# A change to a kernel

A Trainium2 kernel in raw Bass. Each change is traced through the code before it is run; then its result is given, and at the end why.

## The inputs

The reference program's inputs, by name, type and shape:

~~~text
x: float32 [4, 512, 512]
ctx_2048: float32 [4, 512, 512]
mask_1x1xSxS2_fc1: float32 [1, 1, 512, 512]
mask_Bx1xSxS2_ff1: float32 [4, 1, 512, 512]
mask_BxS2_bf1: bool [4, 512]
L0_xattn_ln1_s: float32 [512]
L0_xattn_ln1_b: float32 [512]
L0_xattn_w_qkv: float32 [512, 1536]
L0_xattn_b_qkv: float32 [1536]
L0_xattn_w_ao: float32 [512, 512]
L0_xattn_b_ao: float32 [512]
L0_xattn_ln2_s: float32 [512]
L0_xattn_ln2_b: float32 [512]
L0_xattn_w_q: float32 [512, 512]
L0_xattn_b_q: float32 [512]
L0_xattn_w_kv: float32 [512, 1024]
L0_xattn_b_kv: float32 [1024]
L0_xattn_w_co: float32 [512, 512]
L0_xattn_b_co: float32 [512]
L0_xattn_ln3_s: float32 [512]
L0_xattn_ln3_b: float32 [512]
L0_xattn_w1: float32 [512, 2048]
L0_xattn_b1: float32 [2048]
L0_xattn_w2: float32 [2048, 512]
L0_xattn_b2: float32 [512]
L1_xattn_ln1_w: float32 [512]
L1_xattn_ln1_b: float32 [512]
L1_xattn_q_w: float32 [512, 512]
L1_xattn_q_b: float32 [512]
L1_xattn_k_w: float32 [512, 512]
L1_xattn_k_b: float32 [512]
L1_xattn_v_w: float32 [512, 512]
L1_xattn_v_b: float32 [512]
L1_xattn_cproj_w: float32 [512, 512]
L1_xattn_cproj_b: float32 [512]
L1_xattn_ln2_w: float32 [512]
L1_xattn_ln2_b: float32 [512]
L1_xattn_fc_w: float32 [512, 2048]
L1_xattn_fc_b: float32 [2048]
L1_xattn_proj_w: float32 [2048, 512]
L1_xattn_proj_b: float32 [512]
~~~

## The kernel

This version passes the check below. Parts that the changes do not touch are left out, as marked.

~~~python
import concourse.bass as bass
from concourse import mybir
from contextlib import ExitStack
P = 128
B, S, D = 4, 512, 512
HEADS, HD = 16, 32
HID = 4 * D
KT = D // P
TT = S // P
G = P // HD
NG = HEADS // G
EPS = 1e-5
SCALE = HD ** -0.5
MASKED = 1.7014118346046923e38
QUADS = NG * TT
ITEMS = QUADS * G
UP = HID // 2 // P
SLOTS = 4
RAW = 4
XIN = 6
PROBS = 2 * G
KINDS = ["self", "cross", "mlp", "keys", "mlp"]
UNITS = len(KINDS) * B
OPENS, ENDS = (0, 3 * B), (2 * B - 1, 4 * B - 1)
CHAINS = (range(0, 2 * B), range(3 * B, 4 * B))
SETS = 13
ROLE_ORDER = [[2, 1, 0, 3] if i == 1 else [0, 1, 2, 3] for i in range(SETS)]
HELD = [[0, 1, 2, 3]] * 2 + [[2, 1, 0, 3]] * 6 + [[0, 1, 2, 3]] * 5
EARLY = 5
LOW_ON_DVE = [(0, 0), (0, 1), (0, 3), (7, 2), (7, 3)] + [(i, slot) for i in (1, 2, 8) for slot in (2, 1, 0)] + [(1, 3)] + [(i, slot) for i in (3, 4, 5, 6, 9, 10, 11, 12) for slot in (2, 3)]
TURN_AT = UP + 3
OUT_AT = 6
RING = 3
CTX_AT = {2: -1, 10: 0, 13: 1, 14: 2}
def attends(u):
    return KINDS[u // B] != "mlp"
def splits(job):
    return job[0] in "qk" and KINDS[job[1] // B] == "keys"
def body_of(u):
    return u if u < 2 * B else u - B
def unit_of(body):
    return body if body < 2 * B else body + B
def mlp_of(u):
    return u - 2 * B if u < 3 * B else u - 3 * B
def half_of(u, part):
    return (u + part) % 2
def set_of(u, part=0):
    return [0, 1, 2 + u % B + part, 7, 8 + u % B + part][u // B]
def y_buffer(u):
    kind = KINDS[u // B]
    return (u + 1) % 2 if kind == "self" else u % 2 if kind == "mlp" else 0
def jobs_in(u, s):
    own = [("q", u, 1), ("k", u, 1), ("q", u, 2), ("k", u, 2), ("k", u, 3), ("q", u, 3)]
    if u in OPENS:
        if s < 2:
            return [("v", u, 2 * s), ("v", u, 2 * s + 1)]
        if s < 10:
            return [own[(0, 1, 4, 3, 2, 5)[s - 2]]] if s < 8 else []
    if s < OUT_AT:
        return [own[s]]
    if s < OUT_AT + TT:
        return [("o", u - 1, s - OUT_AT)]
    n = u + 1
    if u in ENDS:
        return [("u", n, s - 10)] if s < 10 + EARLY else []
    return [[("v", n, 0)], [("v", n, 1)], [("v", n, 2)], [("k", n, 0)], [("q", n, 0)], [("v", n, 3)]][s - 10]
def tile_in(u, s):
    n = u + 1
    if attends(n) and KINDS[n // B] != "self":
        return ("e", n, s - 5) if 5 <= s < 9 else ("l", n, s - 9) if 9 <= s < 13 else None
    first = 5 if u in ENDS else 6
    return ("l", n, s - first) if first <= s < first + TT else None
def row_tile_in(u, s):
    tile = tile_in(u, s)
    return tile if tile and tile[0] == "l" else None
def stats_in(u, s):
    n = u + 1
    if attends(n) and KINDS[n // B] != "self":
        return ("l", n, (5, 6, 9, 10).index(s)) if s in (5, 6, 9, 10) else None
    return row_tile_in(u, s + 2)
def highs_in(u, s):
    own = set_of(u)
    if u in OPENS:
        return [(own, 3, s - 2)] if 2 <= s < 2 + KT else []
    if u == B:
        return [(own, 3, s - 14)] if s >= 14 else []
    if u == B + 1:
        return [(own, 3, s + 2)] if s < 2 else []
    if u == B - 1 or u in ENDS:
        n = own + 1
        if 2 <= s < 2 + 3 * KT:
            return [(n, ROLE_ORDER[n][(s - 2) // KT], (s - 2) % KT)]
    return []
class Plan:
    def __init__(self):
        self.t_no, self.a_no, self.d_no, self.split_no = {}, {}, {}, {}
        self.x_no, self.ln_no = {}, {}
        self.bank_of, self.before = {}, {}
        on = [None] * 8
        def entry(key):
            self.t_no[key] = len(self.t_no)
        def tile(key):
            entry(key)
            self.x_no[key] = len(self.x_no)
            if key[0] == "l":
                self.ln_no[key] = len(self.ln_no)
        def job(key, bank):
            numbers = self.d_no if key[0] in "od" else self.a_no
            numbers[key] = len(numbers)
            if splits(key):
                self.split_no[key] = len(self.split_no)
            self.before[key] = on[bank]
            self.bank_of[key] = bank
            on[bank] = key
        def ups(u, first, end):
            for m in range(first, end):
                job(("u", u, m), m % 4)
                if u + 1 < UNITS and 0 <= m - TURN_AT < TT:
                    tile(("l", u + 1, m - TURN_AT))
        def downs(u, part):
            for t in range(TT):
                job(("d", u, part * TT + t), 7 - t % 2)
                if part and u == 3 * B - 1 and t < 2:
                    tile(("e", u + 1, 2 * t))
                    tile(("e", u + 1, 2 * t + 1))
        for t in range(TT):
            tile(("l", 0, t))
        for chain in CHAINS:
            job(("q", chain[0], 0), 0)
            job(("k", chain[0], 0), 1)
            for u in chain:
                for s in range(QUADS):
                    quad = QUADS * body_of(u) + s
                    opening = u in OPENS and s == 0
                    if not opening:
                        entry(("p", G * (quad - 1)))
                        entry(("p", G * (quad - 1) + 1))
                    if not opening:
                        entry(("p", G * (quad - 1) + 2))
                        entry(("p", G * (quad - 1) + 3))
                    if s % TT == 0 and not opening:
                        entry(("r", NG * body_of(u) + s // TT - 1))
                    if tile_in(u, s):
                        tile(tile_in(u, s))
                    for i, key in enumerate(jobs_in(u, s)):
                        job(key, 7 - i)
            u = chain[-1]
            end = QUADS * (body_of(u) + 1)
            for g in range(G):
                entry(("p", G * (end - 1) + g))
            entry(("r", NG * (body_of(u) + 1) - 1))
            ups(u + 1, EARLY, UP)
            for t in range(TT):
                job(("o", u, t), 7 - t % 2)
            for m in range(u + 1, u + 1 + B):
                if m > u + 1:
                    ups(m, 0, UP)
                downs(m, 0)
                ups(m, UP, 2 * UP)
                downs(m, 1)
        self.piece_no, self.low_no = {}, {}
        on_dve = on_pool = 0
        for i, order in enumerate(ROLE_ORDER):
            for slot in order:
                for kt in range(KT):
                    self.piece_no[i, slot, kt] = len(self.piece_no)
                    if (i, slot) in LOW_ON_DVE:
                        self.low_no[i, slot, kt] = ("dve", on_dve)
                        on_dve += 1
                    else:
                        self.low_no[i, slot, kt] = ("pool", on_pool)
                        on_pool += 1
        self.pieces = list(self.piece_no)
        self.bias_no = {}
        for u in range(UNITS):
            for t in range(TT):
                if not attends(u):
                    self.bias_no[u, t] = len(self.bias_no)
        self.mask_no = {(0, t): t for t in range(TT)}
        for u in range(B, 2 * B):
            for t in range(TT):
                self.mask_no[u, t] = len(self.mask_no)
        for u in range(3 * B, 4 * B):
            self.mask_no[u, 0] = len(self.mask_no)
class Unit:
    pass
def xattn_program(nc, ins, out):
    f32, f32r, u8 = mybir.dt.float32, mybir.dt.float32r, mybir.dt.uint8
    ACT = mybir.ActivationFunctionType
    ALU = mybir.AluOpType
    plan = Plan()
    t_no, a_no, d_no, x_no, ln_no, split_no = plan.t_no, plan.a_no, plan.d_no, plan.x_no, plan.ln_no, plan.split_no
    piece_no, low_no, pieces = plan.piece_no, plan.low_no, plan.pieces
    x_in = ins["x"].rearrange("b s d -> (b s) d")
    ctx_in = ins["ctx_2048"].rearrange("b s d -> (b s) d")
    out_rows = out.rearrange("b s d -> (b s) d")
    mask_shared = ins["mask_1x1xSxS2_fc1"].rearrange("a b q k -> (a b q) k")
    mask_batch = ins["mask_Bx1xSxS2_ff1"].rearrange("b a q k -> (b a q) k")
    mask_keys = ins["mask_BxS2_bf1"]
    resid = [nc.dram_tensor(f"resid{i}", (B * S, D), f32, kind="Internal").ap() for i in range(4)]
    L0, L1 = "L0_xattn_", "L1_xattn_"
    def cols(name, c):
        return lambda kt: ins[name][kt * P:(kt + 1) * P, c * D:(c + 1) * D]
    def rows(name, c):
        return lambda kt: ins[name][(c * KT + kt) * P:(c * KT + kt + 1) * P, :]
    def halves(up, down):
        pair = [[cols(up, 2 * h), cols(up, 2 * h + 1), rows(down, 2 * h), rows(down, 2 * h + 1)] for h in range(2)]
        return [pair[i % 2] for i in range(B + 1)]
    weights = [
        [cols(L0 + "w_qkv", 0), cols(L0 + "w_qkv", 1), cols(L0 + "w_qkv", 2), cols(L0 + "w_ao", 0)],
        [cols(L0 + "w_q", 0), cols(L0 + "w_kv", 0), cols(L0 + "w_kv", 1), cols(L0 + "w_co", 0)],
        *halves(L0 + "w1", L0 + "w2"),
        [cols(L1 + "q_w", 0), cols(L1 + "k_w", 0), cols(L1 + "v_w", 0), cols(L1 + "cproj_w", 0)],
        *halves(L1 + "fc_w", L1 + "proj_w"),
    ]
    norms = [("ln1_s", "ln1_b"), ("ln2_s", "ln2_b"), ("ln3_s", "ln3_b")]
    norms = [tuple(L0 + n for n in pair) for pair in norms]
    norms += [(L1 + "ln1_w", L1 + "ln1_b"), (L1 + "ln2_w", L1 + "ln2_b")]
    biases = {0: [(L0 + "b_qkv", 0), (L0 + "b_qkv", 4), (L0 + "b_qkv", 8)],
              1: [(L0 + "b_q", 0), (L0 + "b_kv", 0), (L0 + "b_kv", 4)],
              3: [(L1 + "q_b", 0), (L1 + "k_b", 0), (L1 + "v_b", 0)]}
    hidden_bias = {2: L0 + "b1", 4: L1 + "fc_b"}
    out_bias = [L0 + "b_ao", L0 + "b_co", L0 + "b2", L1 + "cproj_b", L1 + "proj_b"]
    source = [x_in] + resid
    result = resid + [out_rows]
    vec_at, vec_cols, vec_names = {}, 0, []
    for name in (list(norms[0]) + [biases[0][0][0]] + [n for pair in norms for n in pair] + [n for three in biases.values() for n, _ in three]
                 + [n for n in hidden_bias.values()]):
        if name not in vec_at:
            vec_at[name] = vec_cols
            vec_names.append(name)
            vec_cols += ins[name].shape[0] // P
    first_vecs = vec_names[0:3]
    first_cols = vec_at[vec_names[3]]
    ctx = ExitStack()
    with ctx:
        def sb(name, shape, dt=f32):
            return nc.alloc_sbuf_tensor(name, shape, dt)
        def sem(name):
            return ctx.enter_context(nc.semaphore(name))
        arena = (nc.sbuf_base + 31) // 32 * 32
        q32 = sb("q32", [P, NG, S])
        k32 = sb("k32", [P, NG, S])
        mask = sb("mask", [P, TT, S])
        maskadd = sb("maskadd", [P, TT, S])
        hT_hi = nc.alloc_sbuf_tensor_at("hT_hi", [P, UP, S], f32r, offset=arena)
        hT_lo = nc.alloc_sbuf_tensor_at("hT_lo", [P, UP, S], f32r, offset=arena + UP * S * 4)
        parts = [nc.alloc_sbuf_tensor_at(name, [P, RING, S], f32r, offset=arena + i * RING * S * 4)
                 for i, name in enumerate(("q_hi", "k_hi", "q_lo", "k_lo"))]
        qk_hi, qk_lo = parts[0:2], parts[2:4]
        w_hi = sb("w_hi", [P, SLOTS, KT, D], f32r)
        w_lo = sb("w_lo", [P, SLOTS, KT, D], f32r)
        w_raw = sb("w_raw", [P, RAW, D])
        xin = sb("xin", [P, XIN, D])
        yT_hi = [sb("yT_hi", [P, KT, S], f32r), sb("encT_hi", [P, KT, S], f32r)]
        yT_lo = [sb("yT_lo", [P, KT, S], f32r), sb("encT_lo", [P, KT, S], f32r)]
        v_sb = sb("v_sb", [P, 2, TT, D])
        probs = sb("probs", [P, PROBS, S])
        h32 = probs
# ... lines 260 to 270 left out
        stats = sb("stats", [P, XIN, 6])
        moments = sb("moments", [P, XIN, 2])
        rstd = sb("rstd", [P, XIN, 2])
        minus_half = sb("minus_half", [P, 1])
        rowmin = sb("rowmin", [P, ITEMS])
        rowsum = sb("rowsum", [P, ITEMS])
        rinv = sb("rinv", [P, TT * G])
        psum = ctx.enter_context(nc.psum_tensor("psum", [P, 8, S], f32))
        SCORE, TRANS, AV = 0, 4, 6
        const_done = sem("const_done")
        first_loaded = sem("first_loaded")
        vec_loaded = sem("vec_loaded")
        vec_turned = sem("vec_turned")
        vec_done = sem("vec_done")
        w_loaded = [sem(f"w_loaded{i}") for i in range(RAW)]
        qk_loaded = [sem(f"qk_loaded{i}") for i in range(KT)]
        first_hi_done = sem("first_hi_done")
        w_hi_done = sem("w_hi_done")
        w_lo_done = {"pool": sem("w_lo_pool"), "dve": sem("w_lo_dve")}
        bias_loaded = sem("bias_loaded")
        mask_loaded = [sem(f"mask_loaded{i}") for i in range(TT)]
        key_loaded = [sem(f"key_loaded{i}") for i in range(2)]
        mask_done = sem("mask_done")
        x_loaded = [sem(f"x_loaded{i}") for i in range(XIN)]
        ln_stats = sem("ln_stats")
        ln_mom = sem("ln_mom")
        ln_eps = sem("ln_eps")
        ln_rstd = sem("ln_rstd")
        ln_norm = sem("ln_norm")
        x_hi = sem("x_hi")
        x_lo = sem("x_lo")
        a_done = sem("a_done")
        a_free = sem("a_free")
        d_done = sem("d_done")
        d_free = sem("d_free")
        qk_lo_done = sem("qk_lo_done")
        s_done = sem("s_done")
        s_free = sem("s_free")
        rowmin_done = sem("rowmin_done")
        exp_done = sem("exp_done")
        t_done = sem("t_done")
        t_free = sem("t_free")
        av_done = sem("av_done")
        inv_done = sem("inv_done")
        spread_done = sem("spread_done")
        norm_done = sem("norm_done")
        ctx_hi = sem("ctx_hi")
        ctx_lo = sem("ctx_lo")
        early_done = sem("early_done")
        h_hi = sem("h_hi")
        h_lo = sem("h_lo")
        res_loaded = [sem(f"res_loaded{i}") for i in range(TT)]
        res_biased = sem("res_biased")
        body_biased = sem("body_biased")
        stored = [sem(f"stored{i}") for i in range(TT)]
        block = ctx.enter_context(nc.Block())
        def bank(i):
            return psum[:, i, :]
        def ring_at(u, j):
            return (NG * body_of(u) + j) % RING
        def dram_rows(t, u, tt):
            r = (u % B) * S + tt * P
            return t[r:r + P, :]
        def vec(name, c):
            return vecs[:, vec_at[name] + c:vec_at[name] + c + 1]
        def x_slot(key):
            return x_no[key] % XIN
        def staged(key):
            return xin[:, x_slot(key), :].rearrange("p (k q) -> p k q", q=P)
        def activations(key):
            which = y_buffer(key[1]) if key[0] == "l" else 1
            ts = slice(key[2] * P, (key[2] + 1) * P)
            return yT_hi[which][:, :, ts], yT_lo[which][:, :, ts]
        def emptied(key):
            what, u, _ = key
            if what == "e":
                if u == 3 * B:
                    return "u", u - 1, 2 * UP - 1
                return ("k", u - 1, 2 if u - 1 in OPENS else 3) if u > B else ("q", 2, 3)
            if KINDS[u // B] == "self":
                return ("q", u - 2, 3) if u >= 2 else None
            if u == 3 * B:
                return ("u", u - 2, 2 * UP - 1)
            if attends(u):
                return ("q", u - 1, 3)
            if attends(u - 1):
                return ("q", u - 1, 3)
            return ("k", u - 2, 3) if attends(u - 2) else ("u", u - 2, 2 * UP - 1)
        def replaced(i, role):
            u = {1: B - 1, 2: 2 * B - 1, 7: 3 * B - 1, 8: 4 * B - 1}.get(i, 2 * B + i - 3 if i < 7 else 4 * B + i - 9)
            role = HELD[i - 1].index(HELD[i][role])
            if attends(u):
                return [("q", u, 3), ("k", u, 3), ("v", u, 3), ("o", u, 3)][role]
            if i == 7:
                return [("u", u, UP + 3), ("u", u, 2 * UP - 1), ("d", u, 2 * TT - 1), ("d", u, 2 * TT - 1)][role]
            return [("u", u, 3), ("u", u, UP - 1), ("d", u, TT - 1), ("d", u, TT - 1)][role]
        def early(u, m):
            return u - 1 in ENDS and m < EARLY
        def held(i, role):
            return w_hi[:, HELD[i][role]], w_lo[:, HELD[i][role]]
        def wait_job(engine, key):
            if key[0] in "od":
                engine.wait_ge(d_done, d_no[key] + 1)
            else:
                engine.wait_ge(a_done, a_no[key] + 1)
        def wait_low(engine, piece):
            where, n = low_no[piece]
            engine.wait_ge(w_lo_done[where], n + 1)
        def raw_of(piece):
            n = piece_no[piece]
            return probs[:, n, :] if n < 2 * KT else w_raw[:, n % RAW, :]
        def raw_loaded(engine, piece):
            n = piece_no[piece]
            if n < 2 * KT:
                engine.wait_ge(qk_loaded[n // 2], 16)
            else:
                engine.wait_ge(w_loaded[n % RAW], 16 * (n // RAW - 2 * KT // RAW + 1))
        def fetch(engine, piece):
            i, slot, kt = piece
            n = piece_no[piece]
            if n >= 2 * KT + RAW:
                wait_low(engine, pieces[n - RAW])
            engine.dma_start(w_raw[:, n % RAW, :], weights[i][slot](kt)).then_inc(w_loaded[n % RAW], 16)
        def fetch_two(engine, i):
            slot, kt = divmod(2 * i, KT)
            two = ins[L0 + "w_qkv"][kt * P:(kt + 2) * P, slot * D:(slot + 1) * D].rearrange("(k p) d -> p k d", p=P)
            engine.dma_start(probs[:, 2 * i:2 * i + 2, :], two).then_inc(qk_loaded[i], 16)
        def slot_pieces(i, slot):
            return [(i, slot, kt) for kt in range(KT)]
        def next_pieces(u):
            i = set_of(u, 1)
            first, second = slot_pieces(i, 0) + slot_pieces(i, 1), slot_pieces(i, 2) + slot_pieces(i, 3)
            if u != 3 * B - 1:
                return first, second, [], []
            return first, second, slot_pieces(i + 1, 0) + slot_pieces(i + 1, 1), slot_pieces(i + 1, 2)
        @block.sync
        def _(sp):
            def load_tile(key):
                what, u, t = key
                n = x_no[key]
                if n >= XIN:
                    sp.wait_ge(x_lo, n - XIN + 1)
                if what == "e":
                    src = ctx_in
                else:
                    src = source[u // B]
                    if u >= B:
                        sp.wait_ge(stored[t], 16 * (u - B + 1))
                sp.dma_start(xin[:, n % XIN, :], dram_rows(src, u, t)).then_inc(x_loaded[n % XIN], 16)
            def load_res(u, t):
                if u:
                    sp.wait_ge(stored[t], 16 * u)
                sp.dma_start(res[:, t, :], dram_rows(source[u // B], u, t)).then_inc(res_loaded[t], 16)
            def store(what, u, t):
                sp.wait_ge(d_free, d_no[what, u, TT + t if what == "d" else t] + 1)
                sp.dma_start(dram_rows(result[u // B], u, t), res[:, t, :]).then_inc(stored[t], 16)
            def load_out_bias(phase):
                if phase and KINDS[phase - 1] == "mlp":
                    sp.wait_ge(res_biased, B * TT)
                elif phase:
                    sp.wait_ge(body_biased, B * TT * (phase if phase < 3 else 3))
                sp.dma_start(obias[:, :], ins[out_bias[phase]].rearrange("(a n) -> a n", a=1).broadcast_to([P, D]))\
                    .then_inc(bias_loaded, 16)
            def load_mask(u, qt):
                if u:
                    sp.wait_ge(s_free, QUADS * u - TT + qt + 1)
                    sp.wait_ge(mask_done, TT if u == B else plan.mask_no[u - 1, qt] + 1)
                sp.dma_start(mask[:, qt, :], dram_rows(mask_batch if u else mask_shared, u, qt)).then_inc(mask_loaded[qt], 16)
            def load_keys(u):
                if u >= 3 * B + 2:
                    sp.wait_ge(mask_done, plan.mask_no[u - 2, 0] + 1)
                sp.dma_start(mask_u8[:, u % 2, :], mask_keys[u % B:u % B + 1, :].broadcast_to([P, S]))\
                    .then_inc(key_loaded[u % 2], 16)
            def attention_slot(u, s):
                n = u + 1
                kind = KINDS[n // B]
                if u == B and s == 0:
                    load_out_bias(1)
                if kind in ("self", "mlp") and 1 <= s < 5:
                    load_tile(("l", n, s - 1))
                if attends(n) and kind != "self":
                    if 2 <= s < 4:
                        load_tile(("e", n, 2 * s - 4))
                        load_tile(("e", n, 2 * s - 3))
                    if 3 <= s < 5:
                        load_tile(("l", n, s - 3))
                    if 7 <= s < 9:
                        load_tile(("l", n, s - 5))
                if u not in OPENS and OUT_AT < s <= OUT_AT + TT:
                    store("o", u - 1, s - OUT_AT - 1)
                if s == 11:
                    for t in range(TT):
                        load_res(u, t)
                if KINDS[u // B] == "cross" and s == 0:
                    load_mask(u, TT - 1)
                if kind == "cross" and 13 <= s:
                    load_mask(n, s - 13)
                if kind == "keys" and s == 9:
                    load_keys(n)
                for piece in highs_in(u, s + 1) if s + 1 < QUADS else [] if u in ENDS else highs_in(u + 1, 0):
                    fetch(sp, piece)
                if u in ENDS and s == QUADS - 1:
                    for piece in slot_pieces(set_of(n), 3):
                        fetch(sp, piece)
            def turn_over(u):
                load_out_bias(u // B + 1)
                for t in range(TT):
                    store("o", u, t)
                    load_res(u + 1, t)
            def mlp_unit(u):
                first, second, late, later = next_pieces(u)
                if u - 1 not in ENDS:
                    for t in range(TT):
                        load_res(u, t)
                if u - 1 in ENDS:
                    sp.wait_ge(h_hi, 2 * UP * mlp_of(u) + EARLY)
                if u + 1 < UNITS:
                    for t in range(TT):
                        load_tile(("l", u + 1, t))
                if u == 3 * B - 1:
                    load_keys(u + 1)
                    load_tile(("e", u + 1, 0))
                    load_tile(("e", u + 1, 1))
                for piece in first + second + late[0:RAW]:
                    fetch(sp, piece)
                if u == 3 * B - 1:
                    load_out_bias(3)
                    load_tile(("e", u + 1, 2))
                    load_tile(("e", u + 1, 3))
                rest = late[RAW:] + later
                for t in range(TT):
                    store("d", u, t)
                    for piece in rest[2 * t:2 * t + 2]:
                        fetch(sp, piece)
            for t in range(TT):
                load_tile(("l", 0, t))
            for i in range(KT):
                fetch_two(sp, i)
            load_mask(0, 0)
            for piece in slot_pieces(0, 2):
                fetch(sp, piece)
            for name in vec_names[3:]:
                n = ins[name].shape[0] // P
                sp.dma_start(vec_rows[vec_at[name]:vec_at[name] + n, :], ins[name].rearrange("(t p) -> t p", p=P))\
                    .then_inc(vec_loaded, 16)
            for qt in range(1, TT):
                load_mask(0, qt)
            load_out_bias(0)
            for chain in CHAINS:
                for u in chain:
                    for s in range(QUADS):
                        attention_slot(u, s)
                turn_over(chain[-1])
                for u in range(chain[-1] + 1, chain[-1] + 1 + B):
                    mlp_unit(u)
            for t in range(TT):
                sp.wait_ge(stored[t], 16 * UNITS)
        @block.gpsimd
        def _(pool):
            nc.gpsimd.memset(ident[:, :], 0.0).then_inc(const_done, 1)
            nc.gpsimd.memset(minus_half[:, :], -0.5).then_inc(const_done, 1)
            pool.wait_ge(const_done, 2)
            nc.gpsimd.affine_select(out=ident[:, :], in_=ident[:, :], compare_op=ALU.not_equal, fill=1.0, base=0,
                                    pattern=[[-1, P]], channel_multiplier=1).then_inc(const_done, 1)
            def weight_low(piece):
                i, slot, kt = piece
                n = piece_no[piece]
                pool.wait_ge(w_hi_done, n - KT + 1)
                nc.gpsimd.tensor_tensor(w_lo[:, HELD[i][slot], kt, :], raw_of(piece), w_hi[:, HELD[i][slot], kt, :].bitcast(f32),
                                        ALU.subtract).then_inc(w_lo_done["pool"], 1)
            def first_high(kt):
                raw_loaded(pool, (0, 0, kt))
                nc.gpsimd.tensor_copy(w_hi[:, 0, kt, :], raw_of((0, 0, kt))).then_inc(first_hi_done, 1)
            def inverse_deviation(key):
                n, i = ln_no[key] + 1, x_slot(key)
                pool.wait_ge(ln_mom, n)
                nc.gpsimd.tensor_scalar(rstd[:, i, 0:1], moments[:, i, 1:2], EPS, None, ALU.add).then_inc(ln_eps, 1)
                pool.wait_ge(ln_eps, n)
                nc.gpsimd.tensor_tensor(rstd[:, i, 1:2], rstd[:, i, 0:1], minus_half[:, 0:1], ALU.pow).then_inc(ln_rstd, 1)
            def normalise_tile(key):
                n, i = ln_no[key] + 1, x_slot(key)
                inverse_deviation(key)
                pool.wait_ge(ln_rstd, n)
                nc.gpsimd.tensor_scalar(xin[:, i, :], xin[:, i, :], moments[:, i, 0:1], rstd[:, i, 1:2],
                                        ALU.subtract, ALU.mult).then_inc(ln_norm, 1)
            def tile_high(key):
                pool.wait_ge(t_free, t_no[key] + 1)
                before = emptied(key)
                if before:
                    wait_job(pool, before)
                nc.gpsimd.tensor_copy(activations(key)[0], staged(key)).then_inc(x_hi, 1)
            def spread(group):
                pool.wait_ge(inv_done, group + 1)
                if group:
                    pool.wait_ge(t_done, t_no["r", group - 1] + 1)
                nc.gpsimd.tensor_copy(rspread[:, :].rearrange("p (n d) -> p n d", d=HD),
                                      rinv[:, :].unsqueeze(2).broadcast_to([P, TT * G, HD])).then_inc(spread_done, 1)
            def bias_res(u, t):
                if (u % B, t) == (0, 0):
                    pool.wait_ge(bias_loaded, 16 * (u // B + 1))
                pool.wait_ge(res_loaded[t], 16 * (u + 1))
                nc.gpsimd.tensor_tensor(res[:, t, :], res[:, t, :], obias[:, :], ALU.add).then_inc(res_biased, 1)
            def mask_part(u, qt):
                pool.wait_ge(mask_loaded[qt], 16 * (u - B + 2 if u else 1))
                if u:
                    pool.wait_ge(rowmin_done, G * (QUADS * u - TT + qt + 1))
                nc.gpsimd.tensor_scalar(maskadd[:, qt, :], mask[:, qt, :], 1.0, -10000.0, ALU.subtract, ALU.mult)\
                    .then_inc(mask_done, 1)
            def keys_part(u):
                pool.wait_ge(key_loaded[u % 2], 16 * ((u - 3 * B) // 2 + 1))
                if u == 3 * B:
                    pool.wait_ge(d_done, d_no["d", u - 1, 2 * TT - 1] + 1)
                elif u >= 3 * B + 2:
                    pool.wait_ge(rowmin_done, ITEMS * body_of(u - 1))
                nc.gpsimd.tensor_scalar(maskadd[:, u % 2, :], mask_u8[:, u % 2, :], 1.0, MASKED, ALU.subtract, ALU.mult)\
                    .then_inc(mask_done, 1)
            def attention_slot(u, s):
                n = u + 1
                if tile_in(u, s - 1):
                    tile_high(tile_in(u, s - 1))
                if row_tile_in(u, s + 1):
                    normalise_tile(row_tile_in(u, s + 1))
                if s % TT == 0 and not (u in OPENS and s == 0):
                    spread(NG * body_of(u) + s // TT - 1)
                if KINDS[n // B] == "cross" and s >= 14:
                    mask_part(n, s - 14)
                if KINDS[u // B] == "cross" and s < 2:
                    mask_part(u, s + 2)
                if KINDS[n // B] == "keys" and s == 11:
                    keys_part(n)
            def turn_over(u):
                n = u + 1
                spread(NG * (body_of(u) + 1) - 1)
                for piece in slot_pieces(set_of(n), 3):
                    weight_low(piece)
                for t in range(TT):
                    bias_res(n, t)
            def mlp_unit(u):
                first, _, late, _ = next_pieces(u)
                if u - 1 not in ENDS:
                    for t in range(TT):
                        bias_res(u, t)
                for piece in first:
                    weight_low(piece)
                if u + 1 < UNITS:
                    for t in range(TT):
                        normalise_tile(("l", u + 1, t))
                    for t in range(TT):
                        tile_high(("l", u + 1, t))
                for i, piece in enumerate(late):
                    weight_low(piece)
                    if i in (2, 5):
                        tile_high(("e", u + 1, 2 * (i // 3)))
                        tile_high(("e", u + 1, 2 * (i // 3) + 1))
                if u == 3 * B - 1:
                    keys_part(u + 1)
            for t in range(TT):
                inverse_deviation(("l", 0, t))
            for t in range(TT):
                first_high(t)
                tile_high(("l", 0, t))
            mask_part(0, 0)
            for piece in slot_pieces(0, 2):
                weight_low(piece)
            for qt in range(1, TT):
                mask_part(0, qt)
            for chain in CHAINS:
                for u in chain:
# ... lines 639 to 644 left out
        def _(pe):
            mm = nc.tensor.matmul
            def three(dst, lhs, rhs, first, last):
                mm(dst, lhs[0], rhs[0], start=first, stop=False)
                mm(dst, lhs[0], rhs[1], start=False, stop=False)
                return mm(dst, lhs[1], rhs[0], start=False, stop=last)
            def bank_clear(key):
                before = plan.before[key]
                if before is None:
                    return
                if before[0] in "od":
                    pe.wait_ge(d_free, d_no[before] + 1)
                elif splits(before):
                    pe.wait_ge(qk_lo_done, split_no[before] + 1)
                else:
                    pe.wait_ge(a_free, a_no[before] + 1)
            def weights_ready(i, slot):
                wait_low(pe, (i, slot, KT - 1))
            def qk_part(key, kt):
                what, u, j = key
                which = 0 if what == "q" else 1
                tiles, buffer = ("l", y_buffer(u)) if which == 0 or KINDS[u // B] == "self" else ("e", 1)
                if kt == 0:
                    bank_clear(key)
# ... lines 669 to 676 left out
            def v_part(key, kt):
                _, u, t = key
                tiles, buffer = ("l", y_buffer(u)) if KINDS[u // B] == "self" else ("e", 1)
                if kt == 0:
                    bank_clear(key)
# ... lines 682 to 689 left out
            def out_part(key, kt):
                _, u, t = key
                if kt == 0:
                    bank_clear(key)
                    weights_ready(set_of(u), 3)
                    pe.wait_ge(ctx_lo, NG * (body_of(u) + 1))
                ts = slice(t * P, (t + 1) * P)
                end = three(bank(plan.bank_of[key]), (ctxT_hi[:, kt, ts], ctxT_lo[:, kt, ts]),
                            (w_hi[:, 3, kt, :], w_lo[:, 3, kt, :]), kt == 0, kt == KT - 1)
                if kt == KT - 1:
                    end.then_inc(d_done, 1)
# ... lines 701 to 716 left out
            def up_job(u, m):
                for kt in range(KT):
                    up_part(("u", u, m), kt)
# ... lines 720 to 732 left out
            def t_bank(e):
                if e >= 2:
                    pe.wait_ge(t_free, e - 1)
                return psum[:, TRANS + e % 2, :]
            def tile_turn(key):
                if key[0] == "l":
                    pe.wait_ge(ln_norm, ln_no[key] + 1)
                else:
                    pe.wait_ge(x_loaded[x_slot(key)], 16 * (x_no[key] // XIN + 1))
                dst = t_bank(t_no[key])
                for ft in range(KT):
                    end = nc.tensor.transpose(dst[:, ft * P:(ft + 1) * P], xin[:, x_slot(key), ft * P:(ft + 1) * P],
                                              ident[:, :])
                end.then_inc(t_done, 1)
            def item_turn(n):
                pe.wait_ge(exp_done, n + 1)
                dst = t_bank(t_no["p", n])
                for kt in range(KT):
                    end = nc.tensor.transpose(dst[:, kt * P:(kt + 1) * P], probs[:, n % PROBS, kt * P:(kt + 1) * P],
                                              ident[:, :])
                end.then_inc(t_done, 1)
            def reciprocal_turn(group):
                pe.wait_ge(spread_done, group + 1)
                dst = t_bank(t_no["r", group])
                for qt in range(TT):
                    end = nc.tensor.transpose(dst[:, qt * P:(qt + 1) * P], rspread[:, qt * P:(qt + 1) * P], ident[:, :])
                end.then_inc(t_done, 1)
            def scores(u, s):
                j, qt = divmod(s, TT)
                quad = QUADS * body_of(u) + s
                keys = KINDS[u // B] == "keys"
                if qt == 0 and keys:
                    pe.wait_ge(qk_lo_done, max(split_no["q", u, j], split_no["k", u, j]) + 1)
                elif qt == 0:
                    pe.wait_ge(a_free, max(a_no["q", u, j], a_no["k", u, j]) + 1)
                if quad:
# ... lines 769 to 802 left out
            def linear(u, s, quarter):
                jobs = jobs_in(u, s)
                for i in range(quarter * len(jobs), (quarter + 1) * len(jobs)):
                    key, kt = jobs[i // KT], i % KT
                    if key[0] == "o":
                        out_part(key, kt)
                    elif key[0] == "v":
                        v_part(key, kt)
                    elif key[0] == "u":
                        up_part(key, kt)
                    else:
                        qk_part(key, kt)
            def attention_slot(u, s):
                quad = QUADS * body_of(u) + s
                opening = u in OPENS and s == 0
                scores(u, s)
                if u == 0 and s == 0:
                    pe.wait_ge(vec_done, 2)
                if not (u in OPENS and s < 2):
                    values(quad - 2)
                for g in range(G):
# ... lines 824 to 830 left out
            def turn_over(u):
                end = QUADS * (body_of(u) + 1)
                n = u + 1
                values(end - 2)
                if KINDS[u // B] == "keys":
                    pe.wait_ge(rowmin_done, G * end)
                else:
# ... lines 838 to 887 left out
        def _(dve):
            def tile_stats(key):
                n, i = ln_no[key] + 1, x_slot(key)
                dve.wait_ge(x_loaded[i], 16 * (x_no[key] // XIN + 1))
                nc.vector.bn_stats(stats[:, i, :], xin[:, i, :]).then_inc(ln_stats, 1)
                dve.wait_ge(ln_stats, n)
                nc.vector.bn_aggr(moments[:, i, :], stats[:, i, :]).then_inc(ln_mom, 1)
            def tile_low(key):
                dve.wait_ge(x_hi, x_no[key] + 1)
                high, low = activations(key)
                nc.vector.tensor_tensor(low, staged(key), high.bitcast(f32), ALU.subtract).then_inc(x_lo, 1)
            def weight_low(piece):
                i, slot, kt = piece
                n = piece_no[piece]
                if n < KT:
                    dve.wait_ge(first_hi_done, n + 1)
                else:
                    dve.wait_ge(w_hi_done, n - KT + 1)
                nc.vector.tensor_tensor(w_lo[:, HELD[i][slot], kt, :], raw_of(piece), w_hi[:, HELD[i][slot], kt, :].bitcast(f32),
                                        ALU.subtract).then_inc(w_lo_done["dve"], 1)
            def add_residual(key):
                what, u, i = key
                t = i % TT
                dve.wait_ge(d_done, d_no[key] + 1)
                if attends(u):
                    dve.wait_ge(body_biased, TT * body_of(u) + t + 1)
                elif i < TT:
                    dve.wait_ge(res_biased, plan.bias_no[u, t] + 1)
                else:
                    dve.wait_ge(d_free, d_no[what, u, t] + 1)
                nc.vector.tensor_tensor(res[:, t, :], bank(plan.bank_of[key]), res[:, t, :], ALU.add).then_inc(d_free, 1)
            def add_bias(u, t):
                if (u % B, t) == (0, 0):
                    dve.wait_ge(bias_loaded, 16 * (u // B + 1))
                dve.wait_ge(res_loaded[t], 16 * (u + 1))
                nc.vector.tensor_tensor(res[:, t, :], res[:, t, :], obias[:, :], ALU.add).then_inc(body_biased, 1)
            def mask_scores(u, s):
                quad = QUADS * body_of(u) + s
                dve.wait_ge(s_done, G * (quad + 1))
                if not (u in OPENS and s < 2):
                    dve.wait_ge(t_done, t_no["p", G * (quad - 1) - 1] + 1)
                if s < TT and (u == 0 or u >= B):
                    dve.wait_ge(mask_done, plan.mask_no[u, s] + 1)
                half = G * (quad % 2)
                nc.vector.scalar_tensor_tensor(out=probs[:, half:half + G, :], in0=psum[:, SCORE:SCORE + G, :],
                                               scalar=-SCALE,
                                               in1=mask[:, s % TT, :].unsqueeze(1).broadcast_to([P, G, S]),
                                               op0=ALU.mult, op1=ALU.mult).then_inc(s_free, 1)
            def row_minimum(u, s, g):
                quad = QUADS * body_of(u) + s
                n = G * quad + g
                c = n % ITEMS
                if KINDS[u // B] == "keys":
                    if g == 0:
                        dve.wait_ge(s_done, G * (quad + 1))
                        if not (u in OPENS and s < 2):
                            dve.wait_ge(t_done, t_no["p", G * (quad - 1) - 1] + 1)
                        if s == 0:
# ... lines 946 to 955 left out
            def invert(group):
                dve.wait_ge(exp_done, TT * G * (group + 1))
                if group:
                    dve.wait_ge(spread_done, group)
                c = group % NG * TT * G
                nc.vector.reciprocal(rinv[:, :], rowsum[:, c:c + TT * G]).then_inc(inv_done, 1)
            def normalise(group):
                dve.wait_ge(t_free, t_no["r", group] + 1)
                dve.wait_ge(av_done, TT * G * (group + 1))
                nc.vector.tensor_tensor(ctx32[:, group % 2, :], bank(AV), ctx32[:, group % 2, :], ALU.mult).then_inc(norm_done, 1)
            def context_low(group):
                body, j = divmod(group, NG)
                name, c = biases[unit_of(body) // B][2]
                dve.wait_ge(ctx_hi, group + 1)
                nc.vector.scalar_tensor_tensor(out=ctxT_lo[:, j, :], in0=ctx32[:, group % 2, :], scalar=vec(name, c + j),
                                               in1=ctxT_hi[:, j, :].bitcast(f32), op0=ALU.add, op1=ALU.subtract)\
                    .then_inc(ctx_lo, 1)
            def hidden_low(u, m):
                n = 2 * UP * mlp_of(u) + m
                dve.wait_ge(h_hi, n + 1)
                nc.vector.tensor_tensor(hT_lo[:, m % UP, :], h32[:, m % PROBS, :], hT_hi[:, m % UP, :].bitcast(f32),
                                        ALU.subtract)\
                    .then_inc(h_lo, 1)
            def split_low(key):
                what, u, j = key
                which = 0 if what == "q" else 1
                name, c = biases[u // B][which]
                at = ring_at(u, j)
                dve.wait_ge(a_free, a_no[key] + 1)
                nc.vector.scalar_tensor_tensor(out=qk_lo[which][:, at, :], in0=bank(plan.bank_of[key]),
                                               scalar=vec(name, c + j), in1=qk_hi[which][:, at, :].bitcast(f32),
                                               op0=ALU.add, op1=ALU.subtract).then_inc(qk_lo_done, 1)
            def attention_slot(u, s):
                opens = u in OPENS
                base = NG * body_of(u)
                if not opens and OUT_AT < s <= OUT_AT + TT:
                    add_residual(("o", u - 1, s - OUT_AT - 1))
                for key in jobs_in(u, s - 1) if s else [] if opens else jobs_in(u - 1, QUADS - 1):
                    if splits(key):
                        split_low(key)
                if KINDS[u // B] != "keys":
                    mask_scores(u, s)
                if s % TT == 0 and not (opens and s == 0):
                    invert(base + s // TT - 1)
                row_minimum(u, s, 0)
                if tile_in(u, s - 1):
                    tile_low(tile_in(u, s - 1))
                if s in CTX_AT and not (opens and s == 2):
                    context_low(base + CTX_AT[s])
                if s % TT == 1 and not (opens and s == 1):
                    normalise(base + s // TT - 1)
# ... lines 1007 to 1060 left out
            def normalise_first(t):
                dve.wait_ge(ln_rstd, t + 1)
                nc.vector.tensor_scalar(xin[:, t, :], xin[:, t, :], moments[:, t, 0:1], rstd[:, t, 1:2],
                                        ALU.subtract, ALU.mult).then_inc(ln_norm, 1)
# ... lines 1065 to 1086 left out
        def _(act):
            def stage(key):
                act.wait_ge(t_done, t_no[key] + 1)
                src = psum[:, TRANS + t_no[key] % 2, :].rearrange("p (k q) -> p k q", q=P)
                if key[0] == "e":
                    nc.scalar.activation(staged(key), src, ACT.Copy).then_inc(t_free, 1)
                    return
                scale, shift = norms[key[1] // B]
                for ft in range(KT):
                    end = nc.scalar.activation(staged(key)[:, ft, :], src[:, ft, :], ACT.Identity,
                                               bias=vec(shift, ft), scale=vec(scale, ft))
                end.then_inc(t_free, 1)
            def evict(key):
                what, u, i = key
                act.wait_ge(a_done, a_no[key] + 1)
                src = bank(plan.bank_of[key])
                if what == "u":
                    act.wait_ge(x_lo, x_no["l", u, TT - 1] + 1)
                    nc.scalar.activation(xin[:, i, :], src, ACT.Copy).then_inc(a_free, 1)
                    return
                body = body_of(u)
                if what == "v":
                    if body >= 2:
                        act.wait_ge(av_done, ITEMS * (body - 1))
                    nc.scalar.activation(v_sb[:, body % 2, i, :], src, ACT.Copy).then_inc(a_free, 1)
                    return
                if splits(key):
                    if u not in OPENS or i >= RING:
                        act.wait_ge(s_done, G * TT * (NG * body + i - RING + 1))
                    which = 0 if what == "q" else 1
                    name, c = biases[u // B][which]
                    nc.scalar.activation(qk_hi[which][:, ring_at(u, i), :], src, ACT.Identity, bias=vec(name, c + i))\
                        .then_inc(a_free, 1)
                    return
                if u not in OPENS:
                    act.wait_ge(s_done, G * (QUADS * (body - 1) + TT * (i + 1)))
                name, c = biases[u // B][0 if what == "q" else 1]
                nc.scalar.activation((q32 if what == "q" else k32)[:, i, :], src, ACT.Identity, bias=vec(name, c + i))\
                    .then_inc(a_free, 1)
            def copy_item(n):
                e = t_no["p", n]
                act.wait_ge(t_done, e + 1)
                if n >= G:
                    act.wait_ge(av_done, n // G * G)
                nc.scalar.activation(pT[:, n % G, :, :].rearrange("p k q -> p (k q)"), psum[:, TRANS + e % 2, :], ACT.Copy)\
                    .then_inc(t_free, 1)
            def exponent(n):
                c = n % ITEMS
                act.wait_ge(rowmin_done, n + 1)
                nc.scalar.activation(probs[:, n % PROBS, :], probs[:, n % PROBS, :], ACT.Exp, bias=rowmin[:, c:c + 1],
                                     scale=-1.0, accum_out=rowsum[:, c:c + 1]).then_inc(exp_done, 1)
            def copy_reciprocals(group):
                e = t_no["r", group]
                act.wait_ge(t_done, e + 1)
                if group >= 2:
                    act.wait_ge(ctx_lo, group - 1)
                nc.scalar.activation(ctx32[:, group % 2, :], psum[:, TRANS + e % 2, :], ACT.Copy).then_inc(t_free, 1)
            def context_high(group):
                body, j = divmod(group, NG)
                name, c = biases[unit_of(body) // B][2]
                act.wait_ge(norm_done, group + 1)
                if j == 0 and unit_of(body) not in OPENS:
                    act.wait_ge(d_done, d_no["o", unit_of(body) - 1, TT - 1] + 1)
                nc.scalar.activation(ctxT_hi[:, j, :], ctx32[:, group % 2, :], ACT.Identity, bias=vec(name, c + j)).then_inc(ctx_hi, 1)
            def weight_high(piece):
                i, slot, kt = piece
                n = piece_no[piece]
                if i and kt == 0:
                    wait_job(act, replaced(i, slot))
                raw_loaded(act, piece)
                nc.scalar.activation(w_hi[:, HELD[i][slot], kt, :], raw_of(piece), ACT.Copy).then_inc(w_hi_done, 1)
# ... lines 1158 to 1171 left out
            def hidden_high(u, m):
                if early(u, m):
                    act.wait_ge(early_done, EARLY * (u // B // 4) + m + 1)
                else:
                    act.wait_ge(a_free, a_no["u", u, m] + 1)
                if m == UP:
                    act.wait_ge(d_done, d_no["d", u, TT - 1] + 1)
                if m == 0 and u - 1 not in ENDS:
                    act.wait_ge(d_done, d_no["d", u - 1, 2 * TT - 1] + 1)
                nc.scalar.activation(hT_hi[:, m % UP, :], h32[:, m % PROBS, :], ACT.Copy).then_inc(h_hi, 1)
            def attention_slot(u, s):
                quad = QUADS * body_of(u) + s
                opening = u in OPENS and s == 0
                base = NG * body_of(u)
                if not opening:
# ... lines 1187 to 1190 left out
                    exponent(G * quad - 1)
                if s in CTX_AT and not (u in OPENS and s == 2):
                    context_high(base + CTX_AT[s])
                for piece in highs_in(u, s):
                    weight_high(piece)
# ... lines 1196 to 1286 left out
_INS = ['x', 'ctx_2048', 'mask_1x1xSxS2_fc1', 'mask_Bx1xSxS2_ff1', 'mask_BxS2_bf1',
# ... lines 1288 to 1293 left out
def kernel(**inputs):
# ... lines 1295 to 1300 left out
    for name in _INS:
        a = _np.ascontiguousarray(inputs[name])
        arrays[f"in_{name}"] = a
        aps[name] = nc.dram_tensor(f"in_{name}", a.shape, _mybir.dt.from_np(a.dtype), kind="ExternalInput").ap()
    out = nc.dram_tensor("out_0", (B, S, D), _mybir.dt.float32, kind="ExternalOutput").ap()
# ... lines 1306 to 1309 left out
~~~

## The check

Each version is built for the chip and then run in the instruction-level simulator with its race detector on. The run must end, and the outputs must be finite and agree with the reference within bounds. A version can fail by a data race, a semaphore race, a deadlock, NaN or inf, wrong values, a read of memory that it has not written, or a refusal by the build. The simulator fills memory that was never written with NaN and refuses most reads of bytes that still belong to an earlier tile.

## Change 1, to the kernel above

~~~diff
--- before.py
+++ after.py
@@ -31,7 +31,7 @@
 TURN_AT = UP + 3
 OUT_AT = 6
 RING = 3
-CTX_AT = {2: -1, 10: 0, 13: 1, 14: 2}
+CTX_AT = {2: -1, 10: 0, 14: 1, 15: 2}
 def attends(u):
     return KINDS[u // B] != "mlp"
 def splits(job):
@@ -63,11 +63,12 @@
     n = u + 1
     if u in ENDS:
         return [("u", n, s - 10)] if s < 10 + EARLY else []
-    return [[("v", n, 0)], [("v", n, 1)], [("v", n, 2)], [("k", n, 0)], [("q", n, 0)], [("v", n, 3)]][s - 10]
+    return [[("v", n, 0)], [("v", n, 1)], [("q", n, 0)], [("v", n, 2)], [("k", n, 0)], [("v", n, 3)]][s - 10]
 def tile_in(u, s):
     n = u + 1
     if attends(n) and KINDS[n // B] != "self":
-        return ("e", n, s - 5) if 5 <= s < 9 else ("l", n, s - 9) if 9 <= s < 13 else None
+        what, t = ("l", "l", "e", "e")[(s - 5) % 4], (s - 5) % 2 + 2 * ((s - 5) // 4)
+        return (what, n, t) if 5 <= s < 13 else None
     first = 5 if u in ENDS else 6
     return ("l", n, s - first) if first <= s < first + TT else None
 def row_tile_in(u, s):
@@ -76,7 +77,7 @@
 def stats_in(u, s):
     n = u + 1
     if attends(n) and KINDS[n // B] != "self":
-        return ("l", n, (5, 6, 9, 10).index(s)) if s in (5, 6, 9, 10) else None
+        return ("l", n, s - 3) if 3 <= s < 3 + TT else None
     return row_tile_in(u, s + 2)
 def highs_in(u, s):
     own = set_of(u)
@@ -449,13 +450,14 @@
                 if kind in ("self", "mlp") and 1 <= s < 5:
                     load_tile(("l", n, s - 1))
                 if attends(n) and kind != "self":
-                    if 2 <= s < 4:
-                        load_tile(("e", n, 2 * s - 4))
-                        load_tile(("e", n, 2 * s - 3))
-                    if 3 <= s < 5:
-                        load_tile(("l", n, s - 3))
+                    if s in (0, 3):
+                        load_tile(("l", n, 2 * (s // 3)))
+                        load_tile(("l", n, 2 * (s // 3) + 1))
+                    if s == 2:
+                        load_tile(("e", n, 0))
+                        load_tile(("e", n, 1))
                     if 7 <= s < 9:
-                        load_tile(("l", n, s - 5))
+                        load_tile(("e", n, s - 5))
                 if u not in OPENS and OUT_AT < s <= OUT_AT + TT:
                     store("o", u - 1, s - OUT_AT - 1)
                 if s == 11:
~~~

### Trace

1. Hunks in order.
 - `CTX_AT`: context groups 1 and 2 move from slots 13/14 to 14/15 (ctx32 halves, `ctx_hi`, `ctx_lo`).
 - `jobs_in`: slots 12..14 become q0, v2, k0 instead of v2, k0, q0 (bank 7, `a_no`, `split_no`).
 - `tile_in`: for cross and keys units, slots 5..12 become l0, l1, e0, e1, l2, l3, e2, e3 (`t_no`, `x_no`, TRANS banks, xin slots).
 - `stats_in`: l0..l3 at slots 3..6.
 - sync loads: l0, l1 at slot 0; e0, e1 at 2; l2, l3 at 3; e2, e3 at 7 and 8.

2. `CTX_AT`. `normalise` runs at `s % TT == 1`, so group 1 is ready at slot 9 and group 2 at 13, both before 14 and 15. ctx32 reuse: `copy_reciprocals` waits `act.wait_ge(ctx_lo, group - 1)`. Group 3's reciprocals come at slot 0 of the next unit and need group 1 (slot 14). Group 0 of the next unit, at its slot 4, needs the earlier group 2 (slot 15). Group 2, at slot 12, needs group 0 (slot 10). The `o` jobs start at slot 6 of the next unit. Closed by that wait.

3. `jobs_in`, sources. In a cross or keys unit q reads l tiles, while k and v read e tiles. q0 at slot 12 needs l3, turned at 10, with its high and low parts at 11. v0 at 10 needs e0 (7, then 8). v2 at 13 needs e2 (11, then 12). k0 at 14 and v3 at 15 need e3 (12, then 13). For a self unit, l3 is turned at 9, before q0. The waits inside `v_part` and `qk_part` are partly left out. The slot order itself makes no demand backwards.

4. `jobs_in`, destinations. Evicting split q0 waits `s_done >= G * TT * (NG * body - 2)`, which is the scores through slot 7 of the current unit, met by slot 12. The plan and the printed engine loops both call `jobs_in`, so `a_no` and `split_no` follow the new order. Bank 7 is guarded by `bank_clear`, including `pe.wait_ge(qk_lo_done, split_no[before] + 1)`. This closes.

5. Loads. The plan's x order is l0, l1, e0, e1, l2, l3, e2, e3, and sync issues that same order. With six xin slots, e2 is six tiles after l0, so its load at slot 7 waits `x_lo` for l0, normally given at DVE slot 6. l0 at slot 0 waits on the preceding unit's tiles, finished by then. For u = 3, the l loads wait `stored[t] >= 16`, the store of unit 0, long past. In ordinary units this is satisfied.

6. Statistics. l0..l3 at slots 3..6 precede normalisation on the pool queue. `row_tile_in(u, s + 1)` gives l0 at pool slot 4, l1 at 5, l2 at 8 and l3 at 9. `ln_no` order is unchanged, since the l tiles keep their mutual order. `tile_in(u, -1)` returns None through the range test. Closed.

7. Destination of the earlier l tiles: is yT buffer 0 free at slot 6? `tile_high` waits `emptied(key)`; for these units that is `("q", u - 1, 3)`, which is q3 of the unit now being attended. In an ordinary unit q3 is `own[5]` at PE slot 5, so the pool's wait at slot 6 is satisfied. For u = 3 (n = 4) it is also q3 at slot 5. For the e tiles k3 is at slot 4.

8. The opening unit u = 12 (3 * B) with n = 13 needs its own run. `jobs_in` there gives v0..v3 at slots 0 and 1, then `own[(0, 1, 4, 3, 2, 5)[s - 2]]`: q1 at 2, k1 at 3, k3 at 4, k2 at 5, q2 at 6, q3 at 7. The old order met this: e0 at slot 5 needed only k2 (the special case `2 if u - 1 in OPENS`), and l0 came at slot 9. Now `tile_in(12, 5)` is l0 of unit 13. Pool slot 6 calls `tile_high(("l", 13, 0))`, which waits `a_done` for ("q", 12, 3), a job of PE slot 7.

9. Is that forward wait harmless, only stalling the pool? DVE slot 6 issues `row_minimum(12, 6, 0)` and then `tile_low(("l", 13, 0))`, which begins `dve.wait_ge(x_hi, x_no[key] + 1)`. That increment comes only from the blocked `tile_high`. Only g = 0 of slot 6 is issued before it in the printed order; the minima for g = 1..3 are in the left-out tail of the DVE slot. DVE therefore sits behind that wait with those minima still to come.

10. Can PE finish q3 regardless? PE slot 7 begins with `scores(u, s)`, which refills the four SCORE banks. Its waits are left out, but `turn_over` shows the keys form, `pe.wait_ge(rowmin_done, G * end)`. Independently, the plan puts the four item turns of quad 6 in slot 7. `item_turn(n)` waits `exp_done >= n + 1`, and `exponent(n)` waits `rowmin_done >= n + 1`. The items G * 6 + 1 to G * 6 + 3 therefore need the minima held behind DVE. `linear` is split in quarters, one kt of q3 each, so `a_done` for q3 comes with the fourth, after the slot's scores and, by the slot's layout, its item turns. The exact interleaving is partly left out.

11. The cycle: DVE `tile_low` of l0 waits for `x_hi`; pool `tile_high` waits for q3; PE's q3 in slot 7 stands behind slot 6's remaining minima; those stand behind `tile_low` on DVE. The Trainium skill's PSUM page states that VectorE and GpSimd queues are strict FIFO, and that matmuls start and complete in program order. No later instruction overtakes. Unit 0, the other opening unit, has n = 1 of kind self and keeps tiles at 6..9, so its l0 high at pool slot 7 is unaffected by the hunk. The cycle is specific to u = 12.

12. Weighing. The context moves, job permutation, loads and statistics close. The l-first order breaks the opening keys unit: its q3 is at slot 7, but the tile overwriting its operand is demanded at slot 6 by engines PE depends on. The wait protects the data, so no race or wrong value precedes it. The forecast is a hang at unit 12, slots 6 to 7, on every schedule; the residual doubt is the left-out placement of the other row minima.

Verdict before the run: it deadlocks (chance of passing: 6 in 100).

### Result

The version deadlocked.

~~~text
DeadlockException: Deadlock detected!
simulate(): machine quiescent with 5 timeline(s) still parked — deadlock:
  Core 0: PE waits for DVE, DVE waits for PE.
  Core 0: PE is stuck at I-6324 (EventSemaphore, just before kernel.py:650): w_lo_dve (Sem116) is 23 and must be >= 24. DVE I-20028 (TensorTensor, kernel.py:908) would add 1, but comes 13 instructions after I-20015, where DVE is stuck; 100 more instructions would add to it.
  Core 0: DVE is stuck at I-20015 (EventSemaphore, just before kernel.py:934): s_done (Sem143) is 244 and must be >= 248. PE I-6368 (Matmult, kernel.py:787) would add 1, but comes 38 instructions after I-6324, where PE is stuck; 523 more instructions would add to it.
  Core 0: SP is stuck at I-220 (EventSemaphore, just before kernel.py:439): s_free (Sem144) is 61 and must be >= 62. DVE I-20016 (TensorScalarPtr, kernel.py:934) would add 1, but comes 1 instruction after I-20015, where DVE is stuck; 66 more instructions would add to it.
  Core 0: PL is stuck at I-1394 (EventSemaphore, just before kernel.py:563): t_free (Sem148) is 274 and must be >= 279. ACT I-24093 (Activation, kernel.py:1133) would add 1, but comes 1 instruction after I-24092, where ACT is stuck; 653 more instructions would add to it.
  Core 0: ACT is stuck at I-24092 (EventSemaphore, just before kernel.py:1133): t_done (Sem147) is 274 and must be >= 275. PE I-6333 (Matmult, kernel.py:753) would add 1, but comes 8 instructions after I-6324, where PE is stuck; 653 more instructions would add to it.
~~~

## Trying a fix

DVE waits for `s_done` 248, the scores of unit 3, slot 13, while PE stands in slot 12 on `w_lo_dve` 24. Set 0 gives DVE 12 low parts; roles 2, 1, 0 of set 1 bring 16, 20, 24, so 24 is the last q piece. `highs_in` makes its high part at slot 13, and DVE's subtraction follows behind those scores. The permuted `jobs_in` line put q0 at slot 12. The weights must follow the new order: q at 6 to 9, k at 10 to 13; restoring the jobs would undo the purpose. Steps 8 to 11 found a second fault, hidden behind this one: unit 12's q3 at slot 7. It needs slot 5, with k2 still its last k job, as `emptied` expects.

~~~diff
--- before.py
+++ after.py
@@ -25,5 +25,5 @@
 CHAINS = (range(0, 2 * B), range(3 * B, 4 * B))
 SETS = 13
-ROLE_ORDER = [[2, 1, 0, 3] if i == 1 else [0, 1, 2, 3] for i in range(SETS)]
+ROLE_ORDER = [[2, 0, 1, 3] if i == 1 else [0, 1, 2, 3] for i in range(SETS)]
 HELD = [[0, 1, 2, 3]] * 2 + [[2, 1, 0, 3]] * 6 + [[0, 1, 2, 3]] * 5
 EARLY = 5
@@ -56,5 +56,6 @@
             return [("v", u, 2 * s), ("v", u, 2 * s + 1)]
         if s < 10:
-            return [own[(0, 1, 4, 3, 2, 5)[s - 2]]] if s < 8 else []
+            order = (0, 1, 4, 3, 2, 5) if u == 0 else (0, 1, 2, 5, 4, 3)
+            return [own[order[s - 2]]] if s < 8 else []
     if s < OUT_AT:
         return [own[s]]
~~~

Set 1's q weights come four slots earlier, before q0 at 12, and its k weights end at 13, before k0 at 14. Unit 3's q3 at slot 5 frees the old q weights for slot 6. In unit 12 q3 ends at slot 5 before the pool needs it at 6; its ring place is free after slot 3. The new risks are the one-slot margins, notably k2 at 7 for scores at 8, and weight orders fixed in left-out lines. The closed chains weigh more. Chance of passing: 80 in 100.

The patched version passed the check.

The run confirms that the two hunks together end the deadlock with right outputs; the patched version was not run on a chip. The weight order cures the reported wait. The unit 12 hunk, untested alone, rests on left-out minima and PE order, so "found a second fault" means a likely one. All the change's moves stay; unit 12's k2 gives up lead, from slot 5 to 7. Another way is to keep the old tile order for that unit. `tile_in` alone would not do: the loads and `stats_in` would have to keep the old order there too, because slots of `xin` go by the plan's tile order, and so would `jobs_in`, because q0 at slot 12 would stand ahead of the turn of l3.

## Why change 1 failed

A q, k, v or `o` job can start only when its last weight piece is low, and that piece must not lie behind scores that PE issues after the job. The rule is the code's own program order. Before the change q0 stood at slot 14, after the piece's slot. The hang page of the Trainium skill names unsatisfiable semaphore waits as a cause, so a chip would hang too (not run).

The trace in hindsight. The verdict was right, but by a wrong cause: the run stopped in unit 3, while steps 8 to 11 argued from unit 12.

Step 3, "The slot order itself makes no demand backwards", is false: q0 at slot 12 demands a weight piece made at slot 13. Step 7, "For the e tiles k3 is at slot 4", fails for n = 4, whose e tiles wait on ("q", 2, 3). Step 12 is false in counting the "job permutation" among what closes, and in "a hang at unit 12, slots 6 to 7"; the stop is at slots 12 to 13 of unit 3.

Steps 9 and 10 rested on left-out row minima and PE order. No run reached the unit 12 cycle. It is likely real, and the patched version takes it away by giving q3 slot 5 there.

To carry over. When a job moves to an earlier slot, also check that its weights are fetched, made high and made low by then, in the unit where the weight set changes, not only its activations.
